# Ordering the reuse of the x staging slot across user groups in the five-group GNN and layernorm kernel

A Trainium2 kernel in raw Bass, reviewed for correctness before it was run.

## The reference

~~~python
import numpy as np
import jax
import jax.numpy as jnp
def _softmax(x, axis=-1):
    return jax.nn.softmax(x, axis=axis)
def _gelu(x):
    return jax.nn.gelu(x, approximate=True)
def _silu(x):
    return jax.nn.silu(x)
def _sigmoid(x):
    return jax.nn.sigmoid(x)
def _layernorm(x, axis=-1, eps=1e-05):
    m = jnp.mean(x, axis=axis, keepdims=True)
    v = jnp.var(x, axis=axis, keepdims=True)
    return (x - m) / jnp.sqrt(v + eps)
def _scatter_add(tgt, idx, src, axis=0):
    return tgt.at[idx].add(src)
def _segment_sum(src, seg, n):
    return jax.ops.segment_sum(src, seg, n)
kernel_name = 'mk_adj_resnorm_d1_adj_r2_6542ea'
def setup_inputs(seed: int=0):
    np.random.seed(seed)
    _w = jnp.asarray
    def _rec_inputs():
        import jax
        import jax.numpy as jnp
        _gk = jax.random.key(seed)
        x = -8.776e-05 + 1 * jax.random.normal(jax.random.fold_in(_gk, 1), (10000, 128), jnp.float32)
        _a = jax.random.bernoulli(jax.random.fold_in(_gk, 2), 0.0002, (10000, 10000))
        _a = jnp.logical_or(_a, jnp.eye(10000, dtype=bool))
        _af = _a.astype(jnp.float32)
        _af = _af * jax.random.uniform(jax.random.fold_in(_gk, 3), (10000, 10000), jnp.float32, 0.05, 1)
        adj = _af
        return (x, adj)
    x, adj = _rec_inputs()
    def _L0_gnn_setup():
        import jax, jax.numpy as jnp
        import numpy as np
        N_USER = 10000
        N_ITEM = 10000
        HID = 128
        key = jax.random.key(seed)
        k1, k2, k3, k4, k5, k6, k7 = jax.random.split(key, 7)
        scale = 1.0 / np.sqrt(HID)
        return {'user_feat': jax.random.normal(k1, (N_USER, HID), dtype=jnp.float32), 'item_feat': jax.random.normal(k2, (N_ITEM, HID), dtype=jnp.float32), 'adj': jax.random.uniform(k3, (N_USER, N_ITEM), dtype=jnp.float32), 'W_item': jax.random.uniform(k4, (HID, HID), dtype=jnp.float32, minval=-scale, maxval=scale), 'b_item': jax.random.uniform(k5, (HID,), dtype=jnp.float32, minval=-scale, maxval=scale), 'W_user': jax.random.uniform(k6, (HID, HID), dtype=jnp.float32, minval=-scale, maxval=scale), 'b_user': jax.random.uniform(k7, (HID,), dtype=jnp.float32, minval=-scale, maxval=scale)}
    _L0_gnn_all = _L0_gnn_setup()
    _L0_gnn_in = {k: v for k, v in _L0_gnn_all.items() if k in ('item_feat', 'W_item', 'b_item', 'W_user', 'b_user')}
    del _L0_gnn_all
    return {'x': x, 'adj': adj, 'L0_gnn_item_feat': _L0_gnn_in['item_feat'], 'L0_gnn_W_item': _L0_gnn_in['W_item'], 'L0_gnn_b_item': _L0_gnn_in['b_item'], 'L0_gnn_W_user': _L0_gnn_in['W_user'], 'L0_gnn_b_user': _L0_gnn_in['b_user']}
def reference(x, adj, L0_gnn_item_feat, L0_gnn_W_item, L0_gnn_b_item, L0_gnn_W_user, L0_gnn_b_user):
    import jax
    import jax.numpy as jnp
    def _L0_gnn_ref(user_feat, item_feat, adj, W_item, b_item, W_user, b_user):
        import jax, jax.numpy as jnp
        import numpy as np
        N_USER = 10000
        N_ITEM = 10000
        HID = 128
        h = item_feat @ W_item.T + b_item
        b = user_feat @ W_user.T + b_user
        return jax.nn.relu(adj @ h + b)
    x = _layernorm(x + _L0_gnn_ref(x, L0_gnn_item_feat, adj, L0_gnn_W_item, L0_gnn_b_item, L0_gnn_W_user, L0_gnn_b_user), axis=-1)
    return x
_drawn_inputs = setup_inputs
def setup_inputs(seed=0):
    import zlib
    import numpy as np
    out = dict(_drawn_inputs(seed))
    spreads = {}
    factors = {}
    for name, (base, spread) in spreads.items():
        noise = np.random.default_rng([zlib.crc32(name.encode()), seed]).standard_normal(out[name].shape)
        drawn = base * np.exp(spread * noise) if base else spread * noise
        out[name] = jnp.asarray(drawn.astype(out[name].dtype))
    for name, factor in factors.items():
        out[name] = (out[name] * factor).astype(out[name].dtype)
    return out
~~~

## The kernel before

This version failed with a data race:

~~~text
RaceCondition: Single-core race (core 0)
WRITE(raw) without proper synchronization with prior op READ(raw) which is Activation instruction #103, but this WRITE is only synchronized with Activation instructions through #102. The current op is SDMA packets on HWDGE queue of SP (qSPDynamicHW) engines 0,1,2,3,4,5,6,7,8,9,10,11,12,13,14,15 (#88 on engine 0).
Prior Instruction I-603 : ACT Activation out=[dt.float32@res_set:[[2000, 128], [1, 2000]]] in=[dt.float32@raw_set+4000:[[8000, 128], [1, 2000]], 0, 1, 0] func=ActivationFunctionType.Copy 
Current Instruction I-295 :  SP DMACopy out=[dt.float32@raw_set+4000:[[8000, 128], [1, 2000]], R64[SP_bcreg0_lo:SP_bcreg0_hi]] in=[dt.float32@adj_T_set:R[SP_tmp_293][[2000, 128], [1, 2000]], R64[SP_bcreg0_lo:SP_bcreg0_hi]] queue=qSPDynamicHW mode=Copy oob_is_err=True cce_op=AluOpType.bypass single_packet=False ant_dge_precooked=True  update:S[raw_loaded2]+=16
~~~

~~~python
from contextlib import ExitStack
import numpy as np
import concourse.bass as bass
from concourse import mybir
from concourse.alu_op_type import AluOpType as ALU
F32 = mybir.dt.float32
F32R = mybir.dt.float32r
ACT = mybir.ActivationFunctionType
USERS, ITEMS, HID, P = 10000, 10000, 128, 128
EPS = 1e-5
GROUPS = 5
GROUP_USERS = USERS // GROUPS
BANK = 512
BANKS = -(-GROUP_USERS // BANK)
WIDTH = [min(BANK, GROUP_USERS - n * BANK) for n in range(BANKS)]
FULL_TILES = ITEMS // P
TAIL = ITEMS - FULL_TILES * P
TAIL_ROWS = 3 * TAIL
LO_ROW = 2 * TAIL
H_TILES = FULL_TILES + 1
GROUP_ROWS = FULL_TILES * P + TAIL_ROWS
X_STEP, TAIL_STEP = FULL_TILES, FULL_TILES + 1
STEPS = FULL_TILES + 2
SPLIT = STEPS - 1
MULTIPLIED = STEPS - 2
SLOTS = 4
BLOCKS = STEPS // SLOTS
GROUP_START = 0
FIRST_GROUP = 0
FIRST_BATCH = 0
assert STEPS % SLOTS == 0 and TAIL_STEP // SLOTS == BLOCKS - 1
BATCH = BANK // HID
H_BATCHES = -(-H_TILES // BATCH)
CHUNK = 4 * BATCH
CHUNKS = -(-H_TILES // CHUNK)
SUBS = -(-GROUP_USERS // P)
SUB_USERS = [min(P, GROUP_USERS - s * P) for s in range(SUBS)]
SUBS_PER_BANK = BANK // P
HALF_BANKS = BANKS // 2
HALF_SUBS = SUBS // 2
STATS_BLOCKS = (2, 3)
MERGE_BLOCKS = (4, 5)
RSTD_BLOCKS = (6, 7)
NORM_BLOCKS = (8, 9)
WOVEN = 10
STORE_BLOCK = 11
def build(nc, adj_T, x_T, item_T, w_item_T, w_user_T, b_item, b_user, out):
    ctx = ExitStack()
    with ctx:
        def sb(name, shape, dtype=F32):
            return ctx.enter_context(nc.sbuf_tensor(name, shape, dtype))
        def sem(name):
            return ctx.enter_context(nc.semaphore(name))
        raw = sb("raw", [P, SLOTS, GROUP_USERS])
        hi = sb("hi", [P, SLOTS, GROUP_USERS], F32R)
        lo = sb("lo", [P, SLOTS, GROUP_USERS], F32R)
        h_hi = sb("h_hi", [P, H_TILES + 1, HID], F32R)
        h_lo = sb("h_lo", [P, H_TILES + 1, HID], F32R)
        h_tail = sb("h_tail", [TAIL_ROWS, HID], F32R)
        h_sum = sb("h_sum", [P, BATCH * HID])
        res = sb("res", [P, GROUP_USERS])
        stage = sb("stage", [P, 2, CHUNK * P])
        relu = stage[:, 0, 0:GROUP_USERS]
        norm = stage[:, 1, 0:SUBS * HID].rearrange("p (s c) -> p s c", c=HID)
        w_item = sb("w_item", [P, HID])
        w_user = sb("w_user", [P, HID])
        b_item_all = sb("b_item_all", [P, HID])
        b_user_col = sb("b_user_col", [HID, 1])
        ident = sb("ident", [P, P])
        eps_col = sb("eps_col", [P, 1])
        stats = sb("stats", [P, SUBS, 6])
        moments = sb("moments", [P, SUBS, 2])
        std = sb("std", [P, SUBS])
        guess = sb("guess", [P, SUBS])
        check = sb("check", [P, SUBS])
        rstd = sb("rstd", [P, SUBS])
        shift = sb("shift", [P, SUBS])
        acc = ctx.enter_context(nc.psum_tensor("acc", [P, BANKS, BANK], F32))
        aux = ctx.enter_context(nc.psum_tensor("aux", [P, BANKS, BANK], F32))
        weights_loaded = sem("weights_loaded")
        biases_loaded = sem("biases_loaded")
        item_first_loaded = sem("item_first_loaded")
        item_loaded = [sem(f"item_loaded{i}") for i in range(2)]
        raw_loaded = [sem(f"raw_loaded{j}") for j in range(SLOTS)]
        ident_ready = sem("ident_ready")
        fills_ready = sem("fills_ready")
        h_psum_done = sem("h_psum_done")
        h_sum_ready = sem("h_sum_ready")
        h_hi_ready = sem("h_hi_ready")
        h_lo_ready = sem("h_lo_ready")
        w_hi_ready = sem("w_hi_ready")
        w_lo_ready = sem("w_lo_ready")
        tail_stacked = sem("tail_stacked")
        hi_ready = sem("hi_ready")
        lo_ready = sem("lo_ready")
        tail_hi_ready = sem("tail_hi_ready")
        tail_lo_ready = sem("tail_lo_ready")
        step_done = sem("step_done")
        acc_done = sem("acc_done")
        relu_done = sem("relu_done")
        y_ready = sem("y_ready")
        transposed = sem("transposed")
        stats_taken = sem("stats_taken")
        merged = sem("merged")
        std_ready = sem("std_ready")
        guess_ready = sem("guess_ready")
        check_ready = sem("check_ready")
        rstd_ready = sem("rstd_ready")
        shift_ready = sem("shift_ready")
        normed = sem("normed")
        normed_too = sem("normed_too")
        out_stored = sem("out_stored")
        block = ctx.enter_context(nc.Block())
        def banks():
            return [(n, slice(n * BANK, n * BANK + WIDTH[n])) for n in range(BANKS)]
        @block.sync
        def _(sp):
            def load_items(c, skip=0):
                first, end = c * CHUNK + skip, min((c + 1) * CHUNK, H_TILES)
                sp.dma_start(stage[:, c % 2, skip * P:(end - c * CHUNK) * P],
                             item_T[:, first * P:end * P]).then_inc(item_loaded[c % 2], 16)
            def load(g, b, j):
                row = g * GROUP_ROWS + b * (SLOTS * P) + j * P
                sp.dma_start(raw[:, j, :], adj_T[bass.ds(row, P), :]).then_inc(raw_loaded[j], 16)
            def load_start(g):
                for j in range(SLOTS - 1):
                    sp.wait_ge(lo_ready, g * SPLIT + (j - SLOTS + 2))
                    load(g, GROUP_START, j)
                sp.wait_ge(tail_lo_ready, g * BANKS)
                load(g, GROUP_START, SLOTS - 1)
            def load_block(g, b):
                for j in range(SLOTS):
                    sp.wait_ge(lo_ready, g * SPLIT + b * SLOTS + (j - SLOTS + 1))
                    load(g, b, j)
            def load_last_block(g):
                for j in range(SLOTS - 2):
                    sp.wait_ge(lo_ready, g * SPLIT + ((BLOCKS - 1) * SLOTS + j - SLOTS + 1))
                    load(g, BLOCKS - 1, j)
                sp.wait_ge(lo_ready, g * SPLIT + (X_STEP - SLOTS + 1))
                sp.dma_start(raw[:, SLOTS - 2, :], x_T[bass.ds(g * P, P), :]).then_inc(raw_loaded[SLOTS - 2], 16)
                sp.wait_ge(lo_ready, g * SPLIT + (TAIL_STEP - SLOTS + 1))
                sp.dma_start(raw[0:TAIL_ROWS, SLOTS - 1, :],
                             adj_T[bass.ds(g * GROUP_ROWS + FULL_TILES * P, TAIL_ROWS), :]
                             ).then_inc(raw_loaded[SLOTS - 1], 16)
            def store(e, first, end):
                whole = min(end, SUBS - 1)
                rows = out[bass.ds(e * GROUP_USERS + first * P, (whole - first) * P), :]
                sp.dma_start(rows.rearrange("(s p) c -> p s c", p=P), norm[:, first:whole, :]
                             ).then_inc(out_stored, 16)
                if whole < end:
                    sp.dma_start(out[bass.ds(e * GROUP_USERS + whole * P, SUB_USERS[whole]), :],
                                 norm[0:SUB_USERS[whole], whole, :]).then_inc(out_stored, 16)
            sp.dma_start(stage[:, 0, 0:BATCH * P], item_T[:, 0:BATCH * P]).then_inc(item_first_loaded, 16)
            load(FIRST_GROUP, 0, 0)
            load_items(0, skip=BATCH)
            for j in range(1, SLOTS):
                load(FIRST_GROUP, 0, j)
            load_items(1)
            for c in range(2, CHUNKS):
                with sp.Fori(1 if c == 2 else 4 * (c - 2), 4 * (c - 1)) as b:
                    load_block(0, b)
                sp.wait_ge(h_psum_done, 4 * (c - 1))
                load_items(c)
            with sp.Fori(4 * (CHUNKS - 2), BLOCKS - 1) as b:
                load_block(0, b)
            load_last_block(0)
            with sp.Fori(1, GROUPS) as g:
                load_start(g)
                with sp.Fori(1, STORE_BLOCK) as b:
                    load_block(g, b)
                sp.wait_ge(normed, g * 2)
                store(g - 1, 0, SUBS)
                with sp.Fori(STORE_BLOCK, BLOCKS - 1) as b:
                    load_block(g, b)
                load_last_block(g)
            e = GROUPS - 1
            for half in range(2):
                sp.wait_ge(normed, e * 2 + half + 1)
                sp.wait_ge(normed_too, half + 1)
                store(e, half * HALF_SUBS, (half + 1) * HALF_SUBS)
            sp.wait_ge(out_stored, 32 * e + 16 * 3)
        @block.gpsimd
        def _(pool):
            pool.dma_start(b_item_all[:, :], b_item.partition_broadcast(P)).then_inc(biases_loaded, 16)
            pool.dma_start(b_user_col[:, :], b_user).then_inc(biases_loaded, 16)
            pool.memset(ident[:, :], 0.0).then_inc(ident_ready, 1)
            pool.wait_ge(ident_ready, 1)
            pool.affine_select(out=ident[:, :], in_=ident[:, :], compare_op=ALU.not_equal, fill=1.0,
                               base=0, pattern=[[-1, P]], channel_multiplier=1).then_inc(ident_ready, 1)
            pool.wait_ge(h_lo_ready, H_BATCHES)
            for row, part in ((0, h_hi), (TAIL, h_lo), (2 * TAIL, h_hi)):
                pool.dma_start(h_tail[row:row + TAIL, :], part[0:TAIL, FULL_TILES, :]).then_inc(tail_stacked, 16)
            def add_residual(e):
                for n, cols in banks():
                    pool.wait_ge(relu_done, e * BANKS + n + 1)
                    pool.tensor_tensor(res[:, cols], relu[:, cols], res[:, cols], ALU.add).then_inc(y_ready, 1)
            with pool.Fori(0, GROUPS) as e:
                add_residual(e)
        @block.scalar
        def _(act):
            def round_tile(g, b, j):
                act.wait_ge(raw_loaded[j], g * (16 * BLOCKS) + b * 16 + 16)
                act.activation(hi[:, j, :], raw[:, j, :], ACT.Copy).then_inc(hi_ready, 1)
            def round_step(g, b, j):
                act.wait_ge(step_done, g * MULTIPLIED + b * SLOTS + (j - SLOTS + 1))
                round_tile(g, b, j)
            def round_last_block(g):
                for j in range(SLOTS - 2):
                    round_step(g, BLOCKS - 1, j)
                act.wait_ge(step_done, g * MULTIPLIED + (X_STEP - SLOTS + 1))
                act.wait_ge(raw_loaded[SLOTS - 2], g * (16 * BLOCKS) + 16 * BLOCKS)
                act.activation(hi[:, SLOTS - 2, :], raw[:, SLOTS - 2, :], ACT.Copy).then_inc(hi_ready, 1)
                act.activation(res[:, :], raw[:, SLOTS - 2, :], ACT.Copy)
                act.wait_ge(step_done, g * MULTIPLIED + (TAIL_STEP - SLOTS + 1))
                act.wait_ge(raw_loaded[SLOTS - 1], g * (16 * BLOCKS) + 16 * BLOCKS)
                for n, cols in banks():
                    act.activation(hi[0:TAIL_ROWS, SLOTS - 1, cols], raw[0:TAIL_ROWS, SLOTS - 1, cols],
                                   ACT.Copy).then_inc(tail_hi_ready, 1)
            def round_h(q, tiles=BATCH):
                act.wait_ge(h_sum_ready, q + 1)
                act.activation(h_hi[:, bass.ds(q * BATCH, tiles), :].rearrange("p t c -> p (t c)"),
                               h_sum[:, 0:tiles * HID], ACT.Copy).then_inc(h_hi_ready, 1)
            def relus(e):
                for n, cols in banks():
                    act.wait_ge(acc_done, e * BANKS + n + 1)
                    act.activation(relu[:, cols], acc[:, n, 0:WIDTH[n]], ACT.Relu,
                                   bias=b_user_col[:, 0:1]).then_inc(relu_done, 1)
            def take_root(e, half):
                act.wait_ge(merged, e * 2 + half + 1)
                subs = slice(half * HALF_SUBS, (half + 1) * HALF_SUBS)
                act.activation(std[:, subs], moments[:, subs, 1], ACT.Sqrt, bias=eps_col[:, 0:1]
                               ).then_inc(std_ready, 1)
            def normalise(e, half, step=1):
                if half == 0:
                    act.wait_ge(out_stored, e * 32)
                act.wait_ge(shift_ready, e * 2 + half + 1)
                for s in range(half * HALF_SUBS, (half + 1) * HALF_SUBS, step):
                    n, users, col = s // SUBS_PER_BANK, SUB_USERS[s], (s % SUBS_PER_BANK) * P
                    done = act.activation(norm[0:users, s, :], aux[0:users, n, col:col + HID], ACT.Identity,
                                          bias=shift[0:users, s:s + 1], scale=rstd[0:users, s:s + 1])
                done.then_inc(normed, 1)
            act.dma_start(w_item[:, :], w_item_T).then_inc(weights_loaded, 16)
            act.dma_start(w_user[:, :], w_user_T).then_inc(weights_loaded, 16)
            act.preload_act_table(ACT.Sqrt)
            act.wait_ge(weights_loaded, 32)
            act.wait_ge(biases_loaded, 32)
            act.activation(h_hi[:, H_TILES, :], w_user[:, :], ACT.Copy).then_inc(w_hi_ready, 1)
            def round_block_and_h(b, round_one=round_step, tiles=BATCH):
                for j in range(SLOTS):
                    if j == SLOTS // 2:
                        round_h(b + 1, tiles)
                    round_one(0, b, j)
            round_h(0)
            round_block_and_h(0, round_one=round_tile)
            with act.Fori(1, BLOCKS - 2) as b:
                round_block_and_h(b)
            round_block_and_h(BLOCKS - 2, tiles=H_TILES - (H_BATCHES - 1) * BATCH)
            round_last_block(0)
            act.wait_ge(fills_ready, 2)
            with act.Fori(1, GROUPS) as g:
                e = g - 1
                for j in range(SLOTS - 2):
                    act.wait_ge(step_done, g * MULTIPLIED + (j - SLOTS + 3))
                    round_tile(g, GROUP_START, j)
                relus(e)
                for j in range(SLOTS - 2, SLOTS):
                    round_tile(g, GROUP_START, j)
                for b in range(1, WOVEN):
                    for j in range(SLOTS):
                        if b in MERGE_BLOCKS and j == SLOTS // 2:
                            take_root(e, MERGE_BLOCKS.index(b))
                        if b in NORM_BLOCKS and j == 0:
                            normalise(e, NORM_BLOCKS.index(b))
                        round_step(g, b, j)
                with act.Fori(WOVEN, BLOCKS - 1) as b:
                    for j in range(SLOTS):
                        round_step(g, b, j)
                round_last_block(g)
            e = GROUPS - 1
            relus(e)
            take_root(e, 0)
            take_root(e, 1)
            normalise(e, 0, step=2)
            normalise(e, 1, step=2)
        @block.vector
        def _(dve):
            def subtract_step(g, b, j):
                dve.wait_ge(hi_ready, g * SPLIT + b * SLOTS + (j + 1))
                dve.tensor_tensor(lo[:, j, :], raw[:, j, :], hi[:, j, :].bitcast(F32),
                                  ALU.subtract).then_inc(lo_ready, 1)
            def subtract_last_block(g):
                for j in range(SLOTS - 1):
                    subtract_step(g, BLOCKS - 1, j)
                third = slice(LO_ROW, LO_ROW + TAIL)
                for n, cols in banks():
                    dve.wait_ge(tail_hi_ready, g * BANKS + n + 1)
                    dve.tensor_tensor(hi[third, SLOTS - 1, cols], raw[third, SLOTS - 1, cols],
                                      hi[third, SLOTS - 1, cols].bitcast(F32), ALU.subtract
                                      ).then_inc(tail_lo_ready, 1)
            def add_bias(q, bank, tiles=BATCH):
                if q is not FIRST_BATCH:
                    dve.wait_ge(h_lo_ready, q)
                dve.wait_ge(h_psum_done, q + 1)
                dve.tensor_tensor(h_sum[:, 0:tiles * HID].rearrange("p (t c) -> p t c", c=HID),
                                  aux[:, bank, 0:tiles * HID].rearrange("p (t c) -> p t c", c=HID),
                                  b_item_all[:, :].unsqueeze(1).to_broadcast([P, tiles, HID]),
                                  ALU.add).then_inc(h_sum_ready, 1)
            def subtract_h(q, tiles=BATCH):
                dve.wait_ge(h_hi_ready, q + 1)
                part = (slice(None), bass.ds(q * BATCH, tiles), slice(None))
                dve.tensor_tensor(h_lo[part].rearrange("p t c -> p (t c)"), h_sum[:, 0:tiles * HID],
                                  h_hi[part].rearrange("p t c -> p (t c)").bitcast(F32),
                                  ALU.subtract).then_inc(h_lo_ready, 1)
            def take_stats(e, half):
                for n in range(half * HALF_BANKS, (half + 1) * HALF_BANKS):
                    dve.wait_ge(transposed, e * BANKS + n + 1)
                    for s in range(n * SUBS_PER_BANK, (n + 1) * SUBS_PER_BANK):
                        users, col = SUB_USERS[s], (s % SUBS_PER_BANK) * P
                        done = dve.bn_stats(stats[0:users, s, :], aux[0:users, n, col:col + HID])
                    done.then_inc(stats_taken, 1)
            def await_stats(e, half):
                dve.wait_ge(stats_taken, e * BANKS + (half + 1) * HALF_BANKS)
            def merge_stats(half):
                for s in range(half * HALF_SUBS, (half + 1) * HALF_SUBS):
                    done = dve.bn_aggr(moments[0:SUB_USERS[s], s, :], stats[0:SUB_USERS[s], s, :])
                done.then_inc(merged, 1)
            def make_scale(e, half, between=lambda i: None):
                subs, nth = slice(half * HALF_SUBS, (half + 1) * HALF_SUBS), e * 2 + half + 1
                dve.wait_ge(std_ready, nth)
                dve.reciprocal(guess[:, subs], std[:, subs]).then_inc(guess_ready, 1)
                between(0)
                dve.wait_ge(guess_ready, nth)
                dve.scalar_tensor_tensor(out=check[:, subs], in0=moments[:, subs, 1], scalar=EPS, in1=guess[:, subs],
                                         op0=ALU.add, op1=ALU.mult).then_inc(check_ready, 1)
                dve.wait_ge(check_ready, nth * 3 - 2)
                dve.tensor_tensor(check[:, subs], check[:, subs], guess[:, subs], ALU.mult).then_inc(check_ready, 1)
                between(1)
                dve.wait_ge(check_ready, nth * 3 - 1)
                dve.tensor_scalar(check[:, subs], check[:, subs], -0.5, 1.5, ALU.mult, ALU.add
                                  ).then_inc(check_ready, 1)
                dve.wait_ge(check_ready, nth * 3)
                dve.tensor_tensor(rstd[:, subs], check[:, subs], guess[:, subs], ALU.mult).then_inc(rstd_ready, 1)
                between(2)
                dve.wait_ge(rstd_ready, nth)
                dve.scalar_tensor_tensor(out=shift[:, subs], in0=moments[:, subs, 0], scalar=-1.0, in1=rstd[:, subs],
                                         op0=ALU.mult, op1=ALU.mult).then_inc(shift_ready, 1)
                between(3)
            def normalise_too(e, half):
                dve.wait_ge(shift_ready, e * 2 + half + 1)
                for s in range(half * HALF_SUBS + 1, (half + 1) * HALF_SUBS, 2):
                    n, users, col = s // SUBS_PER_BANK, SUB_USERS[s], (s % SUBS_PER_BANK) * P
                    done = dve.tensor_scalar(norm[0:users, s, :], aux[0:users, n, col:col + HID],
                                             rstd[0:users, s:s + 1], shift[0:users, s:s + 1], ALU.mult, ALU.add)
                done.then_inc(normed_too, 1)
            dve.memset(moments[:, :, :], 1.0).then_inc(fills_ready, 1)
            dve.memset(eps_col[:, :], EPS).then_inc(fills_ready, 1)
            dve.wait_ge(fills_ready, 2)
            dve.wait_ge(w_hi_ready, 1)
            dve.wait_ge(biases_loaded, 32)
            dve.tensor_tensor(h_lo[:, H_TILES, :], w_user[:, :], h_hi[:, H_TILES, :].bitcast(F32),
                              ALU.subtract).then_inc(w_lo_ready, 1)
            def subtract_block_and_h(b, bank, tiles=BATCH):
                for j in range(SLOTS):
                    if j == 0:
                        add_bias(b + 1, bank, tiles)
                    if j == SLOTS // 2:
                        subtract_h(b + 1, tiles)
                    subtract_step(0, b, j)
            add_bias(FIRST_BATCH, 0)
            subtract_h(FIRST_BATCH)
            with dve.Fori(0, BLOCKS - 2, 2) as b:
                subtract_block_and_h(b, 1)
                subtract_block_and_h(b + 1, 0)
            subtract_block_and_h(BLOCKS - 2, 1, tiles=H_TILES - (H_BATCHES - 1) * BATCH)
            subtract_last_block(0)
            with dve.Fori(1, GROUPS) as g:
                e = g - 1
                for b in range(WOVEN):
                    if b in STATS_BLOCKS:
                        take_stats(e, STATS_BLOCKS.index(b))
                    if b in MERGE_BLOCKS:
                        await_stats(e, MERGE_BLOCKS.index(b))
                        subtract_step(g, b, 0)
                        merge_stats(MERGE_BLOCKS.index(b))
                        for j in range(1, SLOTS):
                            subtract_step(g, b, j)
                    elif b in RSTD_BLOCKS:
                        make_scale(e, RSTD_BLOCKS.index(b), between=lambda j: subtract_step(g, b, j))
                    else:
                        for j in range(SLOTS):
                            subtract_step(g, b, j)
                with dve.Fori(WOVEN, BLOCKS - 1) as b:
                    for j in range(SLOTS):
                        subtract_step(g, b, j)
                subtract_last_block(g)
            e = GROUPS - 1
            for half in range(2):
                take_stats(e, half)
                await_stats(e, half)
                merge_stats(half)
                make_scale(e, half)
            normalise_too(e, 0)
            normalise_too(e, 1)
        @block.tensor
        def _(pe):
            def multiply_h(q):
                chunk = q * BATCH // CHUNK
                if q == 0:
                    pe.wait_ge(item_first_loaded, 16)
                elif q == 1 or q * BATCH % CHUNK == 0:
                    pe.wait_ge(item_loaded[chunk % 2], 16 * (chunk // 2 + 1))
                if q >= 2:
                    pe.wait_ge(h_sum_ready, q - 1)
                for t in range(q * BATCH, min((q + 1) * BATCH, H_TILES)):
                    at = (t - chunk * CHUNK) * P
                    done = pe.matmul(aux[:, q % 2, (t % BATCH) * HID:(t % BATCH + 1) * HID],
                                     stage[:, chunk % 2, at:at + P], w_item[:, :], start=True, stop=True)
                done.then_inc(h_psum_done, 1)
            def multiply(n, j, weights, moving, start=False, stop=False, rows=P):
                return pe.matmul(acc[:, n, 0:WIDTH[n]], weights, moving[0:rows, j, n * BANK:n * BANK + WIDTH[n]],
                                 start=start, stop=stop)
            def multiply_first_step(g):
                pe.wait_ge(lo_ready, g * SPLIT + 1)
                for n in range(BANKS):
                    if g is not FIRST_GROUP:
                        pe.wait_ge(relu_done, g * BANKS + (n - BANKS + 1))
                    multiply(n, 0, h_hi[:, 0, :], hi, start=True)
                    multiply(n, 0, h_lo[:, 0, :], hi)
                    done = multiply(n, 0, h_hi[:, 0, :], lo)
                done.then_inc(step_done, 1)
            def multiply_step(g, k):
                pe.wait_ge(hi_ready, g * SPLIT + (k + 1))
                for n in range(BANKS):
                    multiply(n, k % SLOTS, h_hi[:, k, :], hi)
                for n in range(BANKS):
                    multiply(n, k % SLOTS, h_lo[:, k, :], hi)
                pe.wait_ge(lo_ready, g * SPLIT + (k + 1))
                for n in range(BANKS):
                    done = multiply(n, k % SLOTS, h_hi[:, k, :], lo)
                done.then_inc(step_done, 1)
            def multiply_last_steps(g):
                pe.wait_ge(lo_ready, (g + 1) * SPLIT)
                for n in range(BANKS):
                    multiply(n, SLOTS - 2, h_hi[:, H_TILES, :], hi)
                    multiply(n, SLOTS - 2, h_lo[:, H_TILES, :], hi)
                    multiply(n, SLOTS - 2, h_hi[:, H_TILES, :], lo)
                    pe.wait_ge(tail_lo_ready, g * BANKS + n + 1)
                    multiply(n, SLOTS - 1, h_tail[:, :], hi, rows=TAIL_ROWS, stop=True).then_inc(acc_done, 1)
            def transpose_banks(e):
                for n in range(BANKS):
                    pe.wait_ge(y_ready, e * BANKS + n + 1)
                    for s in range(n * SUBS_PER_BANK, (n + 1) * SUBS_PER_BANK):
                        users, col = SUB_USERS[s], (s % SUBS_PER_BANK) * P
                        done = pe.transpose(aux[0:users, n, col:col + HID], res[:, s * P:s * P + users], ident[:, :])
                    done.then_inc(transposed, 1)
            pe.wait_ge(weights_loaded, 32)
            pe.wait_ge(ident_ready, 2)
            multiply_h(0)
            multiply_h(1)
            for k in range(FULL_TILES):
                if k % SLOTS == 0:
                    if k // SLOTS + 2 < H_BATCHES:
                        multiply_h(k // SLOTS + 2)
                    pe.wait_ge(h_lo_ready, k // SLOTS + 1)
                if k == 0:
                    multiply_first_step(FIRST_GROUP)
                else:
                    multiply_step(FIRST_GROUP, k)
            pe.wait_ge(w_lo_ready, 1)
            pe.wait_ge(tail_stacked, 48)
            multiply_last_steps(FIRST_GROUP)
            with pe.Fori(1, GROUPS) as g:
                multiply_first_step(g)
                for k in range(1, FULL_TILES):
                    if k == SLOTS:
                        transpose_banks(g - 1)
                    multiply_step(g, k)
                multiply_last_steps(g)
            transpose_banks(GROUPS - 1)
def kernel(x, adj, L0_gnn_item_feat, L0_gnn_W_item, L0_gnn_b_item, L0_gnn_W_user, L0_gnn_b_user):
    import concourse.bacc as bacc
    from concourse.bass_utils import run_bass_kernel_spmd
    def by_group(a_T):
        rows = a_T.shape[0]
        return np.ascontiguousarray(a_T.reshape(rows, GROUPS, GROUP_USERS).transpose(1, 0, 2)).reshape(
            GROUPS * rows, GROUP_USERS)
    adj_T = np.asarray(adj).T
    tail = adj_T[FULL_TILES * P:]
    item_T = np.zeros((HID, H_TILES * P), np.asarray(L0_gnn_item_feat).dtype)
    item_T[:, :ITEMS] = np.asarray(L0_gnn_item_feat).T
    arrays = {
        "adj_T": by_group(np.concatenate([adj_T, tail, tail])),
        "x_T": by_group(np.ascontiguousarray(np.asarray(x).T)),
        "item_T": item_T,
        "w_item_T": np.ascontiguousarray(np.asarray(L0_gnn_W_item).T),
        "w_user_T": np.ascontiguousarray(np.asarray(L0_gnn_W_user).T),
        "b_item": np.asarray(L0_gnn_b_item),
        "b_user": np.asarray(L0_gnn_b_user).reshape(HID, 1),
    }
    nc = bacc.Bacc("TRN2", target_bir_lowering=False, num_devices=1)
    ins = [nc.dram_tensor(name, a.shape, mybir.dt.from_np(a.dtype), kind="ExternalInput").ap()
           for name, a in arrays.items()]
    out = nc.dram_tensor("out", (USERS, HID), F32, kind="ExternalOutput").ap()
    build(nc, *ins, out)
    result = run_bass_kernel_spmd(nc, [arrays], core_ids=[0])
    return result.results[0]["out"]
~~~

## The change

The kernel computes `relu(adj @ h + b)` in five groups of 2000 users, splitting fp32 operands into float32r high and low parts, then adds x and normalises each group while the next group's matmuls run. The x tile passes through slot 2 of `raw`: ScalarE rounds it into `hi` and also copies it unrounded into `res` for the residual. The new semaphore `x_kept` counts those residual copies. The sync engine waits for it before it loads the next group's third tile into that slot.

~~~diff
--- before.py
+++ after.py
@@ -94,8 +94,9 @@
         hi_ready = sem("hi_ready")
         lo_ready = sem("lo_ready")
         tail_hi_ready = sem("tail_hi_ready")
         tail_lo_ready = sem("tail_lo_ready")
+        x_kept = sem("x_kept")
         step_done = sem("step_done")
         acc_done = sem("acc_done")
         relu_done = sem("relu_done")
         y_ready = sem("y_ready")
@@ -124,8 +125,10 @@
                 sp.dma_start(raw[:, j, :], adj_T[bass.ds(row, P), :]).then_inc(raw_loaded[j], 16)
             def load_start(g):
                 for j in range(SLOTS - 1):
                     sp.wait_ge(lo_ready, g * SPLIT + (j - SLOTS + 2))
+                    if j == SLOTS - 2:
+                        sp.wait_ge(x_kept, g)
                     load(g, GROUP_START, j)
                 sp.wait_ge(tail_lo_ready, g * BANKS)
                 load(g, GROUP_START, SLOTS - 1)
             def load_block(g, b):
@@ -209,9 +212,9 @@
                     round_step(g, BLOCKS - 1, j)
                 act.wait_ge(step_done, g * MULTIPLIED + (X_STEP - SLOTS + 1))
                 act.wait_ge(raw_loaded[SLOTS - 2], g * (16 * BLOCKS) + 16 * BLOCKS)
                 act.activation(hi[:, SLOTS - 2, :], raw[:, SLOTS - 2, :], ACT.Copy).then_inc(hi_ready, 1)
-                act.activation(res[:, :], raw[:, SLOTS - 2, :], ACT.Copy)
+                act.activation(res[:, :], raw[:, SLOTS - 2, :], ACT.Copy).then_inc(x_kept, 1)
                 act.wait_ge(step_done, g * MULTIPLIED + (TAIL_STEP - SLOTS + 1))
                 act.wait_ge(raw_loaded[SLOTS - 1], g * (16 * BLOCKS) + 16 * BLOCKS)
                 for n, cols in banks():
                     act.activation(hi[0:TAIL_ROWS, SLOTS - 1, cols], raw[0:TAIL_ROWS, SLOTS - 1, cols],
~~~

## The check

The check is the build for the chip, then a run in the instruction-level simulator with its race detector on. The run must end, and the outputs must be finite and agree with the reference within bounds. The ways it can end:

A. it passes
B. a data race: two accesses to the same memory (SBUF, PSUM or DRAM) that nothing orders, a PSUM bank conflict among them
C. a semaphore race: a wait that different increments can meet, or an increment or clear that is not ordered with a wait and can change what the wait sees
D. deadlock or hang: instructions wait on each other for ever, whether the build finds the cycle, the simulator stops, or the run times out
E. NaN or inf turns up in an output or on the way
F. wrong values: finite, but they differ from the reference by more than the check allows
G. a read of memory that was never written or still holds another tile's data, or an access out of bounds
H. the build refuses the kernel: no space, an operand or instruction that the hardware rules do not allow, or a check of the builder such as low-precision accumulation
I. the chip stops the program with an error

## The review, before the run

**The reported race.** `load_start(g)` overwrites `raw[:, 2, :]`. Its old wait, `lo_ready >= g*79`, reaches ScalarE only through the `hi_ready` copy, one instruction before the `res` copy. The `res` copy now carries `.then_inc(x_kept, 1)`, once per group, so after group g-1 the count is g, and `sp.wait_ge(x_kept, g)` asks for exactly g. The copy does not depend on the new load, so there is no cycle. The first load_start is for g=1. Safe.

**Other `raw` slots.**
- `lo_ready` rises 19*4+3 = 79 times per group. Slots 0 and 1 wait for g*79-2 and g*79-1, which are the subtracts of steps 76 and 77.
- Slot 3 waits for `tail_lo_ready >= g*4`. Each of those subtracts first waited on `tail_hi_ready`, so both readers are covered.
- In the last block, x waits for +75 (step 74) and the tail for +76 (step 75).
- `raw_loaded` gains 320 per slot per group, matching `g * (16 * BLOCKS)`.

**`hi` and `lo`.** `step_done` gains 78 per group. `round_step` waits for the preceding step in its slot. In block 0, slots 0 and 1 wait for steps 76 and 77. Slots 2 and 3 follow `relus(e)`, which has waited for all four `acc_done` increments. VectorE's `lo` writes inherit this through `hi_ready`.

**`res`.** ScalarE writes it; the pool reads it after `relu_done`, which comes from later ScalarE instructions. PE reads it after `y_ready`. ScalarE's next write follows `step_done` counts that PE posts after its transposes.

**`acc`.** `relu_done >= g*4+n-3` is the previous group's bank n. Relu reads one bank while PE writes other banks.

**`stage` aliases.** `relu` and `norm` reuse the item buffers only after `acc_done` or later, past every `multiply_h`.

**Statistics.** `stats_taken` rises four times per group, `merged` twice and `check_ready` six times; the waits agree. `moments` is preset to 1.0, so Sqrt reads nothing unwritten in the 80-user sub-tile.

**Stores.** Four loop trips give 128, and the last group's three DMAs add 48. The final wait is 176.

**Progress.** PE transposes at k=4 need relu and the pool only. VectorE first waits for them in block 2. The store wait at block 11 follows normalisation in blocks 8 and 9. No cycle found.

**Doubtful 1, `norm` in the tail.** `normalise_too` writes odd sub-tiles with no `out_stored` wait. ScalarE's wait for 128 comes after its last signal to VectorE. What orders the group-3 store's reads is the later `raw` loads on the same SP queue, all over 16 engines, seen through `raw_loaded` and `hi_ready`. The Trainium skill's page on DMA bandwidth and descriptors says a later completion implies that earlier reads on that engine's queue finished. The detector's message numbers operations per queue and engine (`#88 on engine 0`), which fits that ordering.

**Doubtful 2, the place that deserves least trust.** In the tail, `normalise(e, half, step=2)` on ScalarE and `normalise_too` on VectorE both read `aux`. Sub-tiles 0 and 1 share bank 0, and nothing orders the two engines. Both only read, and their `norm` outputs are disjoint. The Trainium skill's PSUM page says the chip raises a collision even for two reads of one bank and quadrant. A simulator detector that compares reads with writes would not report it; one that flags any unordered same-bank pair would. The earlier run stopped before this code. The reported message is of the write-against-read kind.

**Numerics.** The tail stacks hi·h_hi, hi·h_lo and lo·h_hi in 48 rows. The reciprocal root gets one Newton step. The residual uses unrounded x. Shapes and group row offsets agree.

A 0.64, B 0.26, C 0.02, D 0.02, E 0.01, F 0.02, G 0.01, H 0.01, I 0.01

Forecast: A.

## The result

The version failed with a data race.

~~~text
PsumBankConflict: PSUM bank conflict (core 0): DVE READ(aux) and the earlier Activation READ(aux) both use PSUM bank 4, partitions 0-31, and nothing orders them: the earlier instruction is Activation instruction #539 and engine DVE is only synchronized with Activation instructions through #537. Two engines may not access one 2048-byte PSUM bank within the same 32-partition quadrant at the same time, reads included and whether or not their bytes overlap (here partitions 0-127 on Activation and 0-127 on DVE): the bank is one single-ported RAM per partition and the hardware does not arbitrate. On trn2 the NEFF runs to completion and NRT reports TRAINIUM_NC_ERROR_TYPE_PSUM_COLLISION (NRT_EXEC_COMPLETED_WITH_ERR, code 1004), a colliding read can return corrupted data and a colliding Activation or DVE write is mostly dropped; measured for every pairing of a PE write, an Activation read or write and a DVE read or write in one block, clean across quadrants and across banks. Order the two with a semaphore wait, or put them on different banks. (neuron-cc's scheduler fences such pairs, in a pass concourse does not run; Tile serializes the accesses to each PSUM bank.)
Prior Instruction I-962 : ACT Activation out=[dt.float32@stage_set+2304:[[4096, 128], [1, 128]]] in=[dt.float32@aux_set+256:[[2048, 128], [1, 128]], dt.float32@shift_set+2:[[16, 128], [1, 1]], dt.float32@rstd_set+2:[[16, 128], [1, 1]], 0] func=ActivationFunctionType.Identity 
Current Instruction I-1467 : DVE TensorScalarPtr wait:S[shift_ready]>=9 out=[dt.float32@stage_set+2176:[[4096, 128], [1, 128]]] in=[dt.float32@aux_set+128:[[2048, 128], [1, 128]], dt.float32@rstd_set+1:[[16, 128], [1, 1]], dt.float32@shift_set+1:[[16, 128], [1, 1]]] op0=AluOpType.mult reverse0=False op1=AluOpType.add reverse1=False apply_transpose=False is_tensor_scalar_addr=False is_scalar_tensor_tensor=False is_tensor_tensor_scan=False negate_second_output=False 
~~~

## The repair

A later version passed the same check. Against the failing version:

~~~diff
--- before.py
+++ after.py
@@ -233,11 +233,11 @@
                 subs = slice(half * HALF_SUBS, (half + 1) * HALF_SUBS)
                 act.activation(std[:, subs], moments[:, subs, 1], ACT.Sqrt, bias=eps_col[:, 0:1]
                                ).then_inc(std_ready, 1)
-            def normalise(e, half, step=1):
+            def normalise(e, half, of_banks=HALF_BANKS):
                 if half == 0:
                     act.wait_ge(out_stored, e * 32)
                 act.wait_ge(shift_ready, e * 2 + half + 1)
-                for s in range(half * HALF_SUBS, (half + 1) * HALF_SUBS, step):
+                for s in range(half * HALF_SUBS, half * HALF_SUBS + of_banks * SUBS_PER_BANK):
                     n, users, col = s // SUBS_PER_BANK, SUB_USERS[s], (s % SUBS_PER_BANK) * P
                     done = act.activation(norm[0:users, s, :], aux[0:users, n, col:col + HID], ACT.Identity,
                                           bias=shift[0:users, s:s + 1], scale=rstd[0:users, s:s + 1])
@@ -283,8 +283,8 @@
             relus(e)
             take_root(e, 0)
             take_root(e, 1)
-            normalise(e, 0, step=2)
-            normalise(e, 1, step=2)
+            normalise(e, 0, of_banks=1)
+            normalise(e, 1, of_banks=1)
         @block.vector
         def _(dve):
             def subtract_step(g, b, j):
@@ -350,7 +350,7 @@
                 between(3)
             def normalise_too(e, half):
                 dve.wait_ge(shift_ready, e * 2 + half + 1)
-                for s in range(half * HALF_SUBS + 1, (half + 1) * HALF_SUBS, 2):
+                for s in range(half * HALF_SUBS + SUBS_PER_BANK, (half + 1) * HALF_SUBS):
                     n, users, col = s // SUBS_PER_BANK, SUB_USERS[s], (s % SUBS_PER_BANK) * P
                     done = dve.tensor_scalar(norm[0:users, s, :], aux[0:users, n, col:col + HID],
                                              rstd[0:users, s:s + 1], shift[0:users, s:s + 1], ALU.mult, ALU.add)
~~~

## Which parts matter

Each of these was run through the same check:

- only the part of the repair at lines 353 to 353 (from `for s in range(half * HALF_SUBS + 1, (half + 1) * HALF_SUBS, 2):`) of the failing version: failed with a data race, as before
- the repair without its part at lines 353 to 353 (from `for s in range(half * HALF_SUBS + 1, (half + 1) * HALF_SUBS, 2):`) of the failing version: failed with a data race, as before

## Why

**The fault.** After the last group's `relus`, two engines share the final normalisation. ScalarE runs `normalise(e, 0, step=2)` and `normalise(e, 1, step=2)`, and so takes the even sub-tiles. VectorE runs `normalise_too`, whose loop `for s in range(half * HALF_SUBS + 1, (half + 1) * HALF_SUBS, 2):` takes the odd ones.

Both read `aux[0:users, n, col:col + HID]` with `n = s // SUBS_PER_BANK`, and `SUBS_PER_BANK` is 4. Every bank therefore holds two sub-tiles for each engine. The split keeps the `norm` outputs disjoint, but it shares all four `aux` banks.

**The reported pair.**
- The VectorE read starts at `aux_set+128` with `shift_set+1`: sub-tile 1.
- The ScalarE read starts at `aux_set+256` with `shift_set+2`: sub-tile 2.
- Both lie in the first 512 columns, which is `aux` bank 0. `acc` fills four banks before it, which fits the tool's "PSUM bank 4".
- The wait `S[shift_ready]>=9` is `e * 2 + half + 1` for `e` = 4 and `half` = 0, so this is the tail.
- Sub-tile 2 is ScalarE's last read of that bank, since 4 and 6 lie in the next one. Sub-tile 1 is VectorE's first read there in this phase.

**Why nothing orders them.** In the tail, VectorE's last waits on ScalarE are in `make_scale`, through `std_ready`. The second reaches only `take_root(e, 1)`, which stands in ScalarE's order before `normalise(e, 0, step=2)`. VectorE posts `shift_ready` itself, so its own wait on that semaphore brings no news of ScalarE. In the other direction, ScalarE waits for `shift_ready`, which VectorE posts before `normalise_too`. `normed` and `normed_too` go only to the sync engine.

The gap from #537 to #539 fits this: `take_root(e, 1)`, then sub-tile 0, then sub-tile 2. The printout does not name #537, so that match is an inference.

**What the change did.** The `x_kept` lines did not create this fault. The diff leaves the tail alone, and the first race, which was reported before, no longer appears. The repair keeps `x_kept` and passes.

**The repair.** It divides the work by bank instead of by parity.
- With `of_banks=1`, ScalarE takes sub-tiles 0–3 and 8–11: `aux` banks 0 and 2.
- `range(half * HALF_SUBS + SUBS_PER_BANK, (half + 1) * HALF_SUBS)` gives VectorE sub-tiles 4–7 and 12–15: banks 1 and 3.
- Every sub-tile is still done once, four per engine and half.
- The default `of_banks=HALF_BANKS` keeps the loop's calls at eight sub-tiles, as before.

This is a cure. No bank is read by both engines in the final normalisation, and the engines can still work in parallel.

**The runs of parts.** Both sides are needed. With only line 353 changed, ScalarE still reads sub-tiles 4 and 6 in VectorE's bank 1, and the check fails. Without line 353, VectorE still reads 1 and 3 in ScalarE's bank 0, and it fails. The signature, range and call lines on ScalarE belong together, because the calls name the new parameter; splitting them was not run.

**Not settled.** The messages of the two partial runs are not printed. In both, the two engines would also write some of the same `norm` sub-tiles, so which access was reported is not known. The report shows missing order, not how long the two reads would overlap. A semaphore between the two engines instead of the new split was not run.

## On a chip

Yes, it could do harm: the Trainium skill's PSUM page reports that a ScalarE read together with a VectorE read of one bank and quadrant raised `PSUM_COLLISION` in every measured execute, ends with status 1004, and mostly gives the readers wrong data. The harm needs the two reads to overlap in time, which the code permits but no chip run of this kernel shows.

## The review in hindsight

The review named the cause and chose another letter. It put the two `aux` reads in its place of least trust, said that sub-tiles share a bank and that "nothing orders the two engines", and cited the rule that two reads collide. It then forecast A, with B at 0.26.

The step that went wrong is the weight given to the first of the two cases it left open, "A simulator detector that compares reads with writes would not report it", backed by "The reported message is of the write-against-read kind". One SBUF message was taken as a hint about what the PSUM check covers. That message says nothing about PSUM banks.

The code had closed the question as far as it could. `s // SUBS_PER_BANK` puts sub-tiles 0 to 3 in one bank, the parity split gives each engine two of them, and VectorE's last wait on ScalarE, `std_ready`, is met by an instruction that stands before ScalarE's reads. With the chip rule stated and no ordering line found, the suspicion was still open, and "Both only read" did not close it.

The review was right that the `x_kept` pair repairs the first race. Its first doubt, about `norm`, drew no report: the repaired version still writes `norm` in the VectorE tail without an `out_stored` wait, and it passed.

## What to carry to other kernels

When two engines divide work on data in PSUM, map every piece to its bank and 32-partition quadrant, and split along bank lines or add a semaphore. Disjoint columns and read-only access do not make one bank safe to share between engines. After the repair of one reported race, examine the code that the stopped run had not reached with the same care, because a run that ends at its first race says nothing about what follows.
